# A change to a kernel

A Trainium2 kernel in raw Bass. Each change is traced through the code before it is run; then its result is given, and at the end why.

## The inputs

The reference program's inputs, by name, type and shape:

~~~text
L0_attn_a_x: float32 [8, 512, 128]
L0_attn_a_W_in: float32 [128, 128]
L0_attn_a_Kx: float32 [64, 1, 3]
L0_attn_a_Kz: float32 [64, 1, 3]
L0_attn_a_W_xproj: float32 [24, 64]
L0_attn_a_W_dt: float32 [64, 8]
L0_attn_a_b_dt: float32 [64]
L0_attn_a_A_log: float32 [64, 8]
L0_attn_a_D: float32 [64]
L0_attn_a_W_out: float32 [128, 128]
L0_attn_b_Wq: float32 [128, 128]
L0_attn_b_bq: float32 [128]
L0_attn_b_Wk: float32 [128, 128]
L0_attn_b_bk: float32 [128]
L0_attn_b_Wv: float32 [128, 128]
L0_attn_b_bv: float32 [128]
L0_attn_b_Wo: float32 [128, 128]
L0_attn_b_bo: float32 [128]
L0_ffn_w_router: float32 [128, 8]
L0_ffn_w_gating: float32 [128, 8]
L0_ffn_w_gate: float32 [8, 128, 512]
L0_ffn_w_up: float32 [8, 128, 512]
L0_ffn_w_down: float32 [8, 512, 128]
~~~

## The kernel

This version passes the check below. Parts that the changes do not touch are left out, as marked.

~~~python
import contextlib
import numpy as np
import concourse.bass as bass
from concourse import mybir
from concourse.alu_op_type import AluOpType as ALU
F32 = mybir.dt.float32
F32R = mybir.dt.float32r
ACT = mybir.ActivationFunctionType
AX = mybir.AxisListType.X
B, L, D = 8, 512, 128
P = 128
TT = L // P
INNER, DSTATE, DTRANK = 64, 8, 8
KT = INNER * DSTATE // P
HEADS, HD = 16, 8
CHUNK, LEFT = 10, 25
QT = 100
NQT = -(-L // QT)
KW = QT + LEFT + 1
E, F = 8, 512
NCH = E * F // P
CPE = F // P
LAG = 4
HH_SSM, HH_ATT = (0, 2), (0, 1, 2, 3)
FORM_ATT = "tanh"
HEAD_ATT = 28
EPS = 1e-5
NEG = -1e30
_COLS = {}
DBG = {}
def _layout():
    at = 0
    for name, n in (("w_bc", 16), ("w_dtx", 128), ("w_dt", 128), ("w_q", 128), ("w_k", 128), ("w_v", 128),
                    ("w_in", 128), ("k_conv", 3),
                    ("b_dt", 1), ("a_log", KT), ("d_skip", 1), ("w_out_y", 128), ("w_out_z", 128),
                    ("w_route", 2 * E), ("b_q", 4), ("b_k", 4),
                    ("b_v", 128), ("w_o", 128), ("b_o", 128), ("ident", 128),
                    ("mask", KW), ("sel", E), ("lo_ssm", 1), ("lo_q", 1),
                    ("lo_k", 1)):
        _COLS[name] = (at, n)
        at += n
    return at
NPACK = _layout()
NRAW = _COLS["w_in"][0]
def build(nc, x_d, pack_d, wg_d, wu_d, wd_d, out_d):
    ctx = contextlib.ExitStack()
    with ctx:
        def sb(name, shape, dt=F32):
            return ctx.enter_context(nc.sbuf_tensor(name, shape, dt))
        def sem(name):
            s = ctx.enter_context(nc.semaphore(name))
            sems.append(s)
            return s
        sems = []
        pack = sb("pack", [P, NPACK - NRAW])
        def pk(name):
            at, n = _COLS[name]
            return pack[:, at - NRAW:at - NRAW + n] if at >= NRAW else raw[:, at:at + n]
        sel = sb("sel", [32 + 2 * E, E], F32R)
        wg = [sb(f"w_gate_{v}", [P, NCH, P], F32R) for v in ("hi", "lo")]
# ... lines 61 to 64 left out
        wv = [sb(f"w_v_{v}", [P, P], F32R) for v in ("hi", "lo")]
        wbc = [sb(f"w_bc_{v}", [P, 2 * DSTATE, INNER], F32R) for v in ("hi", "lo")]
        wdt = [sb(f"w_dt_{v}", [P, P], F32R) for v in ("hi", "lo")]
        neg_a = sb("neg_a", [P, KT])
        bq_lo = sb("bq_lo", [P, 8])
        half = sb("half", [P, TT])
        x1 = sb("x1", [P, TT, D])
        x2 = sb("x2", [P, TT, D])
        x3 = sb("x3", [P, TT, D])
        ffn_out = sb("ffn_out", [P, L])
        fx = [sb(f"ffn_x{s}", [P, L]) for s in range(2)]
# ... lines 76 to 94 left out
        arena = sb("arena", [P, 9, L])
        xb2, zb, delta, tot, cv, sxT = (arena[:, i, :] for i in range(6))
        btile, ctile = arena[:, 6, :], arena[:, 7:9, :]
        dec = arena[:, 4:6, :]
# ... lines 99 to 101 left out
        NU = 8 * KW
# ... lines 103 to 106 left out
        o1 += NQT * HEADS * 9
        att = flat[:, o1:o1 + NQT * D].rearrange("p (t e) -> p t e", t=NQT)
        o1 += NQT * D
        attT = flat[:, 0:L]
# ... lines 111 to 113 left out
        XW = L + 2
# ... lines 115 to 120 left out
        pg = [ctx.enter_context(nc.psum_tensor(f"pg{i}", [P, L], F32)) for i in range(3)]
        pu = [ctx.enter_context(nc.psum_tensor(f"pu{i}", [P, L], F32)) for i in range(2)]
        pd = ctx.enter_context(nc.psum_tensor("pd", [P, L], F32))
        side_ps = [ctx.enter_context(nc.psum_tensor(f"ps{i}", [P, L], F32)) for i in range(2)]
# ... lines 125 to 128 left out
        gated = sem("gated")
        hh_done = {"act": sem("hh_act"), "dve": sem("hh_dve")}
        hl_done, down_done, ffn_ready = sem("hl_done"), sem("down_done"), sem("ffn_ready")
        mix_full, xe_done, xeh_done, xel_done = sem("mix_full"), sem("xe_done"), sem("xeh_done"), sem("xel_done")
# ... lines 133 to 135 left out
        fx_hi, fx_f32, fx_lo, route_exp, mix_ready = (sem("fx_hi"), sem("fx_f32"), sem("fx_lo"), sem("route_exp"),
                                                      sem("mix_ready"))
        silu_x, xs_m, xs_done = sem("silu_x"), sem("xs_m"), sem("xs_done")
        dt_soft, delta_done = sem("dt_soft"), sem("delta_done")
        bx_done, dec_exp, scan_done = sem("bx_done"), sem("dec_exp"), sem("scan_done")
# ... lines 141 to 145 left out
            def __init__(self, eng, s):
                self.eng, self.s, self.n = eng, s, 0
            def count(self, ins):
                self.n += 1
                ins.then_inc(self.s, 1)
            def wait(self):
                self.eng.wait_ge(self.s, self.n)
            def __call__(self, ins):
                self.count(ins)
                self.wait()
        class Banks:
            def __init__(self):
                self.n = {}
                self.sf = {}; self.sr = {}
            def take(self, pe, name):
                u = self.n[name] = len(self.n)
                self.sf[u] = DBG.get("pe")
                if u >= 2:
                    pe.wait_ge(bank_free[u % 2], u // 2)
                return side_ps[u % 2]
            def ps(self, name):
                return side_ps[self.n[name] % 2]
            def fill(self, ins, name):
                ins.then_inc(bank_full[self.n[name] % 2], 1)
            def wait(self, eng, name):
                u = self.n[name]
                eng.wait_ge(bank_full[u % 2], u // 2 + 1)
            def free(self, ins, name):
                self.sr[self.n[name]] = DBG.get("cur")
                ins.then_inc(bank_free[self.n[name] % 2], 1)
            def wait_free(self, eng, name):
                u = self.n[name]
                eng.wait_ge(bank_free[u % 2], u // 2 + 1)
        def split3(out, w, x_parts, first=True, last=True):
            nc.tensor.matmul(out, w[0], x_parts[0], start=first, stop=False)
            nc.tensor.matmul(out, w[0], x_parts[1], start=False, stop=False)
            return nc.tensor.matmul(out, w[1], x_parts[0], start=False, stop=last)
        def pairs(rows_d):
            return rows_d.rearrange("(i r) l d -> i r l d", r=2)
        def rows(x):
            return x[:, :, :].rearrange("p t d -> p (t d)")
# ... lines 187 to 190 left out
        def norm_dve(dve, link, kind, k, x, xn):
            stats, rstd_done, out = ln_sems[kind]
            for t in range(TT):
                link.count(nc.vector.bn_stats(bn6[:, t, :], x[:, t, :]))
            link.wait()
            for t in range(TT):
                nc.vector.bn_aggr(mv[:, t, :], bn6[:, t, :]).then_inc(stats, 1)
            yield 1
            dve.wait_ge(rstd_done, k + 1)
            for t in range(TT):
                nc.vector.tensor_scalar(xn[:, t, :], x[:, t, :], mv[:, t, 0:1], rstd[:, t:t + 1],
                                        ALU.subtract, ALU.mult).then_inc(out, 1)
        def norm_pool(pool, link, kind, k):
            stats, rstd_done, _ = ln_sems[kind]
            pool.wait_ge(stats, TT * (k + 1))
            link(nc.gpsimd.tensor_scalar(rstd[:, :], mv[:, :, 1], EPS, None, ALU.add))
            nc.gpsimd.tensor_tensor(rstd[:, :], rstd[:, :], half[:, :], ALU.pow).then_inc(rstd_done, 1)
        def norm_pe(pe, b, kind, k, name, xn):
            ps = b.take(pe, name)
            pe.wait_ge(ln_sems[kind][2], TT * (k + 1))
            for t in range(TT):
                last = nc.tensor.transpose(ps[:, t * P:(t + 1) * P], xn[:, t, :], ident)
            b.fill(last, name)
        class Finish:
            @staticmethod
            def programs():
                return dict(pe=Finish.pe, dve=Finish.dve)
            @staticmethod
            def pe(pe, link, b, ph, k):
                yield ph.o
                name = (ph, "fin")
                ps = b.take(pe, name)
                if not ph.first:
                    pe.wait_ge(ffn_ready, ph.m)
                for t in range(TT):
                    last = nc.tensor.transpose(ps[:, t * P:(t + 1) * P], ffn_out[:, t * P:(t + 1) * P], ident)
                b.fill(last, name)
            @staticmethod
            def dve(dve, link, b, ph, k):
                yield ph.o
                name, (src, dst) = (ph, "fin"), ph.fin
                b.wait(dve, name)
                b.free(nc.vector.tensor_tensor(rows(dst), b.ps(name)[:, :], rows(src), ALU.add), name)
                b.wait_free(dve, name)
        class Head:
            @staticmethod
            def programs():
                return dict(pe=Head.pe, act=Head.act, dve=Head.dve, pool=Head.pool)
            @staticmethod
            def at(ph):
                return ph.t_head
            @staticmethod
            def pe(pe, link, b, ph, k):
                t0, slot = ph.t_head, ph.slot
                yield t0 + 2
                norm_pe(pe, b, "ffn_ln", k, (ph, "ln2"), xn_arena)
                yield t0 + 4
                name = (ph, "route")
                ps = b.take(pe, name)
                pe.wait_ge(fx_f32, k + 1)
                for t in range(TT):
                    last = nc.tensor.matmul(ps[:, t * 2 * E:(t + 1) * 2 * E], fx[slot][:, t * P:(t + 1) * P],
                                            pk("w_route"), start=True, stop=True)
                b.fill(last, name)
                yield t0 + 7
                name = (ph, "mixT")
                ps = b.take(pe, name)
                pe.wait_ge(mix_ready, k + 1)
                for t in range(TT):
                    last = nc.tensor.transpose(ps[0:2 * E, t * P:(t + 1) * P], cwhl[:, t, :], ident)
                b.fill(last, name)
            @staticmethod
            def act(act, link, b, ph, k):
                t0, slot = ph.t_head, ph.slot
                yield t0 + 3
                b.wait(act, (ph, "ln2"))
                ps = b.ps((ph, "ln2"))
                nc.scalar.copy(fx[slot][:, :], ps[:, :]).then_inc(fx_f32, 1)
                nc.scalar.copy(fxh[slot][:, :], ps[:, :]).then_inc(fx_hi, 1)
                yield t0 + 5
                b.wait_free(act, (ph, "route"))
# ... lines 272 to 274 left out
                b.wait(act, (ph, "mixT"))
                b.free(nc.scalar.copy(cwT[slot], b.ps((ph, "mixT"))[0:2 * E, :]), (ph, "mixT"))
            @staticmethod
            def dve(dve, link, b, ph, k):
                t0, slot = ph.t_head, ph.slot
                yield t0
                for s in norm_dve(dve, link, "ffn_ln", k, ph.x_out, xn_arena):
                    yield t0 + s
                yield t0 + 4
                dve.wait_ge(fx_hi, k + 1)
                b.free(nc.vector.tensor_tensor(fxl[slot][:, :], b.ps((ph, "ln2"))[:, :],
                                               fxh[slot][:, :].bitcast(F32), ALU.subtract), (ph, "ln2"))
                yield t0 + 5
                name = (ph, "route")
# ... lines 289 to 310 left out
            def pool(pool, link, b, ph, k):
                yield ph.t_head
                norm_pool(pool, link, "ffn_ln", k)
        class Ssm:
            @staticmethod
            def programs():
                return dict(pe=Ssm.pe, act=Ssm.act, dve=Ssm.dve, pool=Ssm.pool)
            @staticmethod
            def pe(pe, link, b, ph, k0):
                yield 2
                norm_pe(pe, b, "ssm_ln", k0, (ph, "ln1"), xn_arena)
                yield 4
                ps = b.take(pe, (ph, "win"))
                b.wait_free(pe, (ph, "ln1"))
                b.fill(nc.tensor.matmul(ps[:, :], pk("w_in"), sxT, start=True, stop=True), (ph, "win"))
                yield 8
                pe.wait_ge(xs_done, k0 + 1)
                ps = b.take(pe, (ph, "dt"))
                for v in range(2):
                    last = nc.tensor.matmul(ps[:, :], wdt[v][:, :], xs, start=v == 0, stop=v == 1)
                b.fill(last, (ph, "dt"))
                for k in range(KT):
                    for w, name in ((0, (ph, "b", k)), (DSTATE, (ph, "c", k))):
                        yield 8 + 3 * k + (w > 0)
                        ps = b.take(pe, name)
                        for v in range(2):
                            last = nc.tensor.matmul(ps[:, :],
                                                    wbc[v][:, w + 2 * k:w + 2 * k + 2, :].rearrange("p a b -> p (a b)"),
                                                    xs, start=v == 0, stop=v == 1)
                        b.fill(last, name)
                yield 23
                ps = b.take(pe, (ph, "proj"))
                pe.wait_ge(y_done, KT * (k0 + 1))
                for t in range(TT):
                    out = ps[:, t * P:(t + 1) * P]
                    nc.tensor.matmul(out, tot[:, t * P:(t + 1) * P], pk("w_out_y"), start=True, stop=False)
                    last = nc.tensor.matmul(out, zb[0:INNER, t * P:(t + 1) * P], pk("w_out_z")[0:INNER, :],
                                            start=False, stop=True)
                b.fill(last, (ph, "proj"))
            @staticmethod
            def act(act, link, b, ph, k0):
                yield 3
                b.wait(act, (ph, "ln1"))
                b.free(nc.scalar.copy(sxT, b.ps((ph, "ln1"))[:, :]), (ph, "ln1"))
                yield 6
                b.wait_free(act, (ph, "win"))
                nc.scalar.activation(xb2[0:INNER, :], cv[0:INNER, :], ACT.Silu).then_inc(silu_x, 1)
                nc.scalar.activation(xb2[INNER:P, :], cv[0:INNER, :], ACT.Silu).then_inc(silu_x, 1)
                act.wait_ge(silu_x, 3 * k0 + 2)
                nc.scalar.activation(xsm, xb2, ACT.Copy, scale=pk("lo_ssm")).then_inc(xs_m, 1)
                yield 7
                nc.scalar.activation(zb[0:INNER, :], cv[INNER:P, :], ACT.Silu).then_inc(silu_x, 1)
                for k in range(KT):
                    yield 9 + 3 * k
                    if k >= 1:
                        act.wait_ge(scan_done, KT * k0 + k)
                    b.wait(act, (ph, "b", k))
                    b.free(nc.scalar.activation(btile, b.ps((ph, "b", k))[:, :], ACT.Tanh), (ph, "b", k))
                    if k >= 2:
                        act.wait_ge(y_done, KT * k0 + k - 1)
                    b.wait(act, (ph, "c", k))
                    b.free(nc.scalar.activation(ctile[:, k % 2, :], b.ps((ph, "c", k))[:, :], ACT.Tanh, scale=-1.0),
                           (ph, "c", k))
                    if k == 0:
                        yield 10
                        b.wait_free(act, (ph, "dt"))
                        link(nc.scalar.activation(delta, delta, ACT.Exp))
# ... lines 378 to 387 left out
            def dve(dve, link, b, ph, k0):
# ... lines 389 to 394 left out
                ps, kc = b.ps((ph, "win")), pk("k_conv")
                link(nc.vector.tensor_scalar(cv, ps[:, :], kc[:, 1:2], None, ALU.mult))
                link(nc.vector.scalar_tensor_tensor(cv[:, 1:L], ps[:, 0:L - 1], kc[:, 0:1], cv[:, 1:L], ALU.mult, ALU.add))
                b.free(nc.vector.scalar_tensor_tensor(cv[:, 0:L - 1], ps[:, 1:L], kc[:, 2:3], cv[:, 0:L - 1],
                                                      ALU.mult, ALU.add), (ph, "win"))
                yield 7
# ... lines 401 to 424 left out
                dve.wait_ge(res_loaded, 16 * (k0 + 1))
                b.free(nc.vector.tensor_tensor(rows(ph.x_out), b.ps((ph, "proj"))[:, :], rows(ph.x_out), ALU.add),
                       (ph, "proj"))
                b.wait_free(dve, (ph, "proj"))
# ... lines 429 to 446 left out
        class Pre:
            @staticmethod
            def programs():
                return dict(pe=Pre.pe, act=Pre.act, dve=Pre.dve, pool=Pre.pool)
            @staticmethod
            def pe(pe, link, b, ph, k):
                t0 = ph.t_pre
                yield t0 + 2
                norm_pe(pe, b, "att_ln", k, (ph, "ln3"), xn_out)
                for g in range(4):
                    yield t0 + 5 + g
                    if g == 0:
                        b.wait_free(pe, (ph, "ln3"))
                    for w, name in ((wq, (ph, "q", g)), (wk, (ph, "k", g))):
                        ps = b.take(pe, name)
                        wa = [w[v][:, g, :, :, :].rearrange("p a b c -> p (a b c)") for v in range(2)]
                        b.fill(split3(ps[:, :], wa, (axh[:, 0:L], axl[:, 0:L])), name)
            @staticmethod
            def act(act, link, b, ph, k):
                t0 = ph.t_pre
                yield t0 + 3
                b.wait(act, (ph, "ln3"))
                nc.scalar.copy(axh[:, 0:L], b.ps((ph, "ln3"))[:, :]).then_inc(x_hi, 1)
                for g in range(4):
                    yield t0 + 5 + g
                    for j, v in enumerate("qk"):
                        b.wait(act, (ph, v, g))
                        dst = q3[:, g, :] if v == "q" else k3[:, g, 0:L]
                        nc.scalar.activation(dst, b.ps((ph, v, g))[:, :], ACT.Identity,
                                             bias=bq_lo[:, 4 * j + g:4 * j + g + 1], scale=pk("lo_" + v)).then_inc(q_lo_m, 1)
            @staticmethod
            def dve(dve, link, b, ph, k):
                t0 = ph.t_pre
                yield t0
                for s in norm_dve(dve, link, "att_ln", k, x2, xn_out):
                    yield t0 + s
                yield t0 + 4
# ... lines 484 to 494 left out
            def pool(pool, link, b, ph, k):
                yield ph.t_pre
                norm_pool(pool, link, "att_ln", k)
        UNITS = [(i, p) for i in range(NQT) for p in range(2)]
        NUNIT = len(UNITS)
        def size(i):
            nq = min(QT, L - i * QT)
            left = LEFT if i else 0
            return nq, nq + left, i * QT - left, LEFT - left
        class Att:
            @staticmethod
            def programs():
                return dict(pe=Att.pe, act=Att.act, dve=Att.dve, pool=Att.pool)
            @staticmethod
            def at(ph, n):
                return ph.t_att + 1 + (n * PACE[0]) // PACE[1]
            @staticmethod
            def end(ph):
                return Att.at(ph, NUNIT - 1) + 3
            @staticmethod
            def pe(pe, link, b, ph, k):
                at = lambda n: Att.at(ph, n)
                for half_v in range(2):
                    yield ph.t_att
                    name = (ph, "v", half_v)
                    ps = b.take(pe, name)
                    for i in range(4 * half_v, min(NQT, 4 * half_v + 4)):
                        _, nk, k0, _ = size(i)
                        nke = nk + nk % 2
                        out = ps[0:nke, (i % 4) * P:(i % 4 + 1) * P]
                        xw = [a[:, k0:k0 + nke] for a in (axh, axl)]
                        nc.tensor.matmul(out, xw[0], wv[0][:, :], start=True, stop=False)
                        nc.tensor.matmul(out, xw[1], wv[0][:, :], start=False, stop=False)
                        last = nc.tensor.matmul(out, xw[0], wv[1][:, :], start=False, stop=True)
                    b.fill(last, name)
                def scores(n):
                    i, p = UNITS[n]
                    nq, nk, k0, _ = size(i)
                    nke = nk + nk % 2
                    for rr in range(2):
                        r, name = 2 * p + rr, (ph, "s", n, rr)
                        ps = b.take(pe, name)
                        for g in range(4):
                            last = nc.tensor.matmul(ps[0:nq, g * KW:g * KW + nke],
                                                    q3[32 * r:32 * r + 32, g, i * QT:i * QT + nq],
                                                    k3[32 * r:32 * r + 32, g, k0:k0 + nke], start=True, stop=True)
                        b.fill(last, name)
                yield at(0)
                if ph.m > 0 or ph.pre:
                    b.wait_free(pe, ph.pre_ends[0])
                    b.wait_free(pe, ph.pre_ends[1])
                scores(0)
                for n in range(NUNIT):
                    i, p = UNITS[n]
                    nq, nk, _, _ = size(i)
                    if n + 1 < NUNIT:
                        yield at(n + 1)
                        scores(n + 1)
                    yield at(n) + 3
                    pe.wait_ge(s_exp, NUNIT * k + n + 1)
                    for rr in range(2):
                        name = (ph, "t", n, rr)
                        ps = b.take(pe, name)
                        for g in range(4):
                            last = nc.tensor.transpose(ps[0:nk, g * QT:g * QT + nq], s_u[n % 2][0:nq, rr, g, 0:nk],
                                                       ident[0:nq, 0:nq])
                        b.fill(last, name)
                    yield at(n) + 3.5
                    name = (ph, "o", n)
                    ps = b.take(pe, name)
                    b.wait_free(pe, (ph, "t", n, 0))
                    b.wait_free(pe, (ph, "t", n, 1))
                    if n == 0:
                        b.wait_free(pe, (ph, "v", 1))
                    for rr in range(2):
                        for g in range(4):
                            h = 4 * g + 2 * p + rr
                            last = nc.tensor.matmul(ps[0:nq, (rr * 4 + g) * 9:(rr * 4 + g + 1) * 9],
                                                    pt_u[0:nk, rr, g, 0:nq], v_t[0:nk, i, h, :], start=True, stop=True)
                    b.fill(last, name)
                yield Att.end(ph) + 1
                ps = b.take(pe, (ph, "attT"))
                b.wait_free(pe, (ph, "o", NUNIT - 1))
                for i in range(NQT):
                    nq = size(i)[0]
                    last = nc.tensor.transpose(ps[:, i * QT:i * QT + nq], att[0:nq, i, :], ident[0:nq, 0:nq])
                b.fill(last, (ph, "attT"))
                yield Att.end(ph) + 2
                ps = b.take(pe, (ph, "proj"))
                b.wait_free(pe, (ph, "attT"))
                for t in range(TT):
                    last = nc.tensor.matmul(ps[:, t * P:(t + 1) * P], attT[:, t * P:(t + 1) * P], pk("w_o"),
                                            start=True, stop=True)
                b.fill(last, (ph, "proj"))
            @staticmethod
            def act(act, link, b, ph, k):
                at = lambda n: Att.at(ph, n)
                for n in range(NUNIT):
                    i, p = UNITS[n]
                    nq, nk, _, _ = size(i)
                    yield at(n) + 2
                    act.wait_ge(s_sub, NUNIT * k + n + 1)
                    u = s_u[n % 2][0:nq, :, :, 0:nk]
                    nc.scalar.activation(u, u, ACT.Exp, scale=float(HD) ** -0.5).then_inc(s_exp, 1)
                    yield at(n) + 3
                    if n >= 1:
                        b.wait(act, (ph, "o", n - 1))
                    for rr in range(2):
                        name = (ph, "t", n, rr)
                        b.wait(act, name)
                        ps = b.ps(name)[0:nk, 0:4 * QT].rearrange("p (g q) -> p g q", g=4)[:, :, 0:nq]
                        b.free(nc.scalar.copy(pt_u[0:nk, rr, :, 0:nq], ps), name)
                yield Att.end(ph) + 1
                b.wait(act, (ph, "attT"))
                b.free(nc.scalar.copy(attT, b.ps((ph, "attT"))[:, :]), (ph, "attT"))
            @staticmethod
            def dve(dve, link, b, ph, k):
                at = lambda n: Att.at(ph, n)
                yield ph.t_att
                link(nc.vector.memset(v_t[:, :, :, HD:HD + 1], 1.0))
                for half_v in range(2):
                    b.wait(dve, (ph, "v", half_v))
                    lo, hi = 4 * half_v, min(NQT, 4 * half_v + 4)
                    for i in range(lo, hi):
# ... lines 619 to 625 left out
                        else:
                            link.count(ins)
                def masked(n):
                    i, p = UNITS[n]
                    nq, nk, _, m0 = size(i)
                    mask = pk("mask")[:, m0:m0 + nk]
                    if n >= 2:
                        b.wait(dve, (ph, "t", n - 2, 1))
                    for rr in range(2):
                        name = (ph, "s", n, rr)
                        b.wait(dve, name)
                        ps = b.ps(name)[0:nq, 0:4 * KW].rearrange("p (g k) -> p g k", g=4)[:, :, 0:nk]
                        b.free(nc.vector.tensor_tensor(s_u[n % 2][0:nq, rr, :, 0:nk], ps,
                                                       mask[0:nq, :].unsqueeze(1).broadcast_to([nq, 4, nk]), ALU.add),
                               name)
                    b.wait_free(dve, (ph, "s", n, 0))
                    b.wait_free(dve, (ph, "s", n, 1))
                    if n >= 1:
                        dve.wait_ge(s_sub, NUNIT * k + n)
                    nc.vector.reduce_max(smax[0:nq, :, :], s_u[n % 2][0:nq, :, :, 0:nk], AX).then_inc(s_max, 1)
                def normalised(n):
                    i, p = UNITS[n]
                    nq = size(i)[0]
                    name = (ph, "o", n)
                    b.wait(dve, name)
                    ps = b.ps(name)[0:nq, 0:72].rearrange("p (r g e) -> p r g e", r=2, g=4)
                    link(nc.vector.reciprocal(rinv[0:nq, :, :], ps[:, :, :, HD]))
                    b.free(nc.vector.tensor_tensor(
                        att[0:nq, i, :].rearrange("p (g r e) -> p r g e", g=4, r=4)[:, 2 * p:2 * p + 2, :, :],
                        ps[:, :, :, 0:HD], rinv[0:nq, :, :].unsqueeze(3).broadcast_to([nq, 2, 4, HD]), ALU.mult), name)
                yield at(0)
                masked(0)
                for n in range(NUNIT):
                    if n + 1 < NUNIT:
                        yield at(n + 1)
                        masked(n + 1)
                    yield at(n) + 3.5
                    normalised(n)
                yield Att.end(ph) + 2
                b.wait(dve, (ph, "proj"))
                dve.wait_ge(x2_bias, k + 1)
                if ph.store is not None:
                    dve.wait_ge(stored, 16 * ph.store_n)
                b.free(nc.vector.tensor_tensor(rows(ph.x_out), b.ps((ph, "proj"))[:, :], rows(x2), ALU.add), (ph, "proj"))
                b.wait_free(dve, (ph, "proj"))
            @staticmethod
            def pool(pool, link, b, ph, k):
                yield ph.t_att
                if ph.pre:
                    pool.wait_ge(ln_sems["att_ln"][2], TT * ph.pre_n)
                nc.gpsimd.tensor_tensor(x2[:, :, :], x2[:, :, :], pk("b_o").unsqueeze(1).broadcast_to([P, TT, D]),
                                        ALU.add).then_inc(x2_bias, 1)
                for n in range(NUNIT):
                    i, p = UNITS[n]
                    nq, nk, _, _ = size(i)
                    yield Att.at(ph, n)
                    pool.wait_ge(s_max, NUNIT * k + n + 1)
                    for rr in range(2):
                        u = s_u[n % 2][0:nq, rr, :, 0:nk]
                        ins = nc.gpsimd.tensor_tensor(u, u, smax[0:nq, rr, :].unsqueeze(2).broadcast_to([nq, 4, nk]),
                                                      ALU.subtract)
                        if rr == 0:
                            link(ins)
                        else:
                            ins.then_inc(s_sub, 1)
        PACE = (2, 1)
        class Phase:
            def __init__(self, main=None, fin=None, ssm=False, pre=False, att=False, slot=0, x_out=None,
                         load=None, store=None, form="silu", hh_act=(), t_pre=0, t_att=0, t_head=0):
                self.main, self.fin, self.ssm, self.pre, self.att = main, fin, ssm, pre, att
                self.slot, self.x_out, self.load, self.store = slot, x_out, load, store
                self.form, self.hh_act = form, hh_act
                self.t_pre, self.t_att, self.t_head = t_pre, t_att, t_head
            def stages(self):
                out = []
                for on, cls, k in ((self.fin, Finish, 0), (self.ssm, Ssm, self.ssm_n), (self.pre, Pre, self.pre_n - 1),
                                   (self.att, Att, self.att_n), (self.x_out is not None, Head, self.head_n)):
                    if on:
                        out.append((cls, k))
                return out
        def run_block(phases, setup=False):
            b = Banks()
            counts = dict(ssm=0, pre=0, att=0, head=0, store=0)
            for m, ph in enumerate(phases):
                ph.m, ph.first, ph.o = m, m == 0, 0 if m == 0 else 5
                ph.ssm_n, ph.att_n, ph.head_n = counts["ssm"], counts["att"], counts["head"]
                counts["ssm"] += ph.ssm
                counts["pre"] += ph.pre
                counts["att"] += ph.att
                counts["head"] += ph.x_out is not None
                counts["store"] += ph.store is not None
                ph.pre_n, ph.store_n = counts["pre"], counts["store"]
                owner = ph if ph.pre else phases[m - 1]
                ph.pre_ends = ((owner, "q", 3), (owner, "k", 3))
            mains = [ph for ph in phases if ph.main is not None]
            assert mains == phases[:len(mains)]
            NC = NCH * len(mains)
# ... lines 723 to 730 left out
            def of(c):
                return phases[c // NCH]
            def hh_eng(c):
                return "act" if c % 4 in of(c).hh_act else "dve"
            def hh_count(c):
                return sum(hh_eng(x) == hh_eng(c) for x in range(c + 1))
            def reads(c):
                n = sum(of(x).form == of(c).form for x in range(c + 1))
                return (gate_done, c + 1) if of(c).form == "silu" else (gated, n)
            def w_part(j, v):
                return (wg, wu, wd)[j // E][v][:, CPE * (j % E):CPE * (j % E + 1), :].rearrange("p a b -> p (a b)")
            def interleave(engine, eng, link, steps):
                streams = []
                def place(ph, slot):
                    return NCH * ph.m + (min(slot, NCH - 1) if ph.m < len(phases) - 1 else slot)
                for ph in phases:
                    for cls, k in ph.stages():
                        if engine in cls.programs():
                            gen = cls.programs()[engine](eng, link, b, ph, k)
                            streams.append([place(ph, next(gen)), ph, gen])
                def run(c):
                    DBG["cur"] = c; DBG[engine] = c
                    while streams:
                        first = min(streams, key=lambda s: s[0])
                        if first[0] > c:
                            return
                        slot = next(first[2], None)
                        if slot is None:
                            streams.remove(first)
                        else:
                            first[0] = max(first[0], place(first[1], slot))
                for c, step in enumerate(steps):
                    rest = step()
                    for _ in rest or ():
                        run(c)
                    run(c + 0.5)
                run(10 ** 6)
            with nc.Block() as block:
                @block.tensor
                def _(pe):
                    def gate_bank(use):
                        n = ring[use]
                        if n >= 3:
                            kind, x = uses[n - 3]
                            if kind == "g":
                                pe.wait_ge(*reads(x))
                            else:
                                pe.wait_ge(xe_done, x + 1)
                        return pg[n % 3]
                    def mix(e):
                        main = of(CPE * e).main
                        ps = gate_bank(("mix", e))
                        if e % E == 0 and e > 0:
                            b.wait_free(pe, (phases[e // E - 1], "mixT"))
                        nc.tensor.matmul(ps[:, :], sel[32 * main:32 * main + 2 * E, e % E:e % E + 1].broadcast_to([2 * E, P]),
                                         cwT[main], start=True, stop=True).then_inc(mix_full, 1)
                    def chunk(c):
                        if c < NC:
                            main = of(c).main
                            if c % NCH == 0 and c:
                                b.wait_free(pe, (phases[c // NCH - 1], "ln2"))
                            ps = gate_bank(("g", c))
                            split3(ps[:, :], [w[:, c % NCH, :] for w in wg], (fxh[main][:, :], fxl[main][:, :])).then_inc(g_full, 1)
                        for e in (c // CPE, c // CPE + 1):
                            if ("mix", e) in ring and ((c == CPE * e and e % E == 0) or (c == CPE * e - 2 and e % E)):
# ... lines 796 to 807 left out
                        if 0 <= d < NC:
# ... lines 809 to 811 left out
                            split3(pd[:, :], [w[:, d % NCH, :] for w in wd], (hh_b[:, d % 3, :], hl_b[:, d % 3, :]),
                                   first=d % NCH == 0, last=d % NCH == NCH - 1).then_inc(down_done, 1)
                    if setup:
                        pe.wait_ge(packed, 32)
                        nc.tensor.matmul(pg[0][:, 0:P], pk("w_dtx")[0:DTRANK, :], pk("w_dt")[0:DTRANK, :],
                                         start=True, stop=True).then_inc(wdt_full, 1)
                        pe.wait_ge(w_small, 1)
                    interleave("pe", pe, None, [lambda c=c: chunk(c) for c in range(steps_n)])
                @block.sync
                def _(sp):
# ... lines 822 to 824 left out
                    for m, ph in enumerate(phases):
                        if ph.load is not None:
                            src = pairs(x_d)[ph.load[0]][ph.load[1]].rearrange("(t p) d -> p t d", p=P)
                            if m:
                                b.wait(sp, (phases[m - 1], "proj"))
                            sp.dma_start(x_raw, src).then_inc(raw_loaded, 16)
                            if ph.fin:
                                b.wait_free(sp, (ph, "fin"))
                            sp.dma_start(ph.x_out[:, :, :], src).then_inc(res_loaded, 16)
                        if setup:
                            for j in range(3 * E):
# ... lines 836 to 842 left out
                        if ph.store is not None:
                            b.wait_free(sp, (ph, "fin"))
                            sp.dma_start(pairs(out_d)[ph.store[0]][ph.store[1]].rearrange("(t p) d -> p t d", p=P), ph.fin[1][:, :, :]).then_inc(stored, 16)
                    if counts["store"]:
                        sp.wait_ge(stored, 16 * counts["store"])
                @block.scalar
                def _(act):
                    link = Chain(act, act_step)
                    def chunk(c):
                        if (c - LAG) % NCH == 0 and c >= NCH:
                            out_of(c // NCH - 1)
                        if c < NC:
# ... lines 855 to 857 left out
                            ps = pg[ring[("g", c)] % 3]
                            if of(c).form == "silu":
                                nc.scalar.activation(h_b[:, c % 3, :], ps[:, :], ACT.Silu).then_inc(gate_done, 1)
                            else:
                                nc.scalar.activation(h_b[:, c % 3, :], ps[:, :], ACT.Tanh, scale=0.5).then_inc(gate_done, 1)
# ... lines 863 to 874 left out
                    def out_of(m):
                        act.wait_ge(down_done, NCH * (m + 1))
                        if phases[m].fin:
                            b.wait(act, (phases[m], "fin"))
                        scale = 1.0 if phases[m].form == "silu" else 0.5
                        nc.scalar.mul(ffn_out[:, :], pd[:, :], scale).then_inc(ffn_ready, 1)
                    def split_w(j):
                        act.wait_ge(w_loaded[j % 3], 16 * (j // 3 + 1))
                        nc.scalar.copy(w_part(j, 0), h_b[:, j % 3, :]).then_inc(w_hi, 1)
# ... lines 884 to 890 left out
                def _(dve):
                    link = Chain(dve, dve_step)
                    def expert_in(e):
                        dve.wait_ge(mix_full, e + 1)
                        if e >= 1:
                            dve.wait_ge(xel_done, e)
                        nc.vector.tensor_tensor(xe[:, :], pg[ring[("mix", e)] % 3][:, :], fx[of(CPE * e).main][:, :],
                                                ALU.mult).then_inc(xe_done, 1)
                    def chunk(c):
                        d = c - 1
                        if 0 <= d < NC:
                            h = h_b[:, d % 3, :]
                            dve.wait_ge(gate_done, d + 1)
                            if of(d).form == "tanh":
                                nc.vector.scalar_tensor_tensor(h, h, 1.0, pg[ring[("g", d)] % 3][:, :], ALU.add,
                                                               ALU.mult).then_inc(gated, 1)
# ... lines 907 to 918 left out
                    def split_w(j):
                        dve.wait_ge(w_hi, j + 1)
                        nc.vector.tensor_tensor(w_part(j, 1), h_b[:, j % 3, :], w_part(j, 0).bitcast(F32),
                                                ALU.subtract).then_inc(w_lo, 1)
                    def small_weights():
                        def both(dst, src):
                            link(nc.vector.tensor_copy(dst[0], src))
                            link(nc.vector.tensor_tensor(dst[1], src, dst[0].bitcast(F32), ALU.subtract))
# ... lines 927 to 934 left out
                        both([w[:, :] for w in wv], pk("w_v"))
                        both([w[:, :, :] for w in wbc], pk("w_bc").unsqueeze(2).broadcast_to([P, 2 * DSTATE, INNER]))
                        link(nc.vector.tensor_copy(sel[:, :], pk("sel")[0:32 + 2 * E, :]))
                        dve.wait_ge(wdt_full, 1)
# ... lines 939 to 953 left out
                    def chunk(c):
                        if c % CPE == 3 and (c + 1) % NCH and c < NC or c < NC and c % NCH == 0:
                            e = c // CPE if c % NCH == 0 else c // CPE + 1
                            pool.wait_ge(xeh_done, e + 1)
                            nc.gpsimd.tensor_tensor(xel[:, e % 2, :], xe[:, :], xeh[:, e % 2, :].bitcast(F32),
                                                    ALU.subtract).then_inc(xel_done, 1)
                        d = c - 2
                        if 0 <= d < NC:
                            pool.wait_ge(hh_done[hh_eng(d)], hh_count(d))
                            nc.gpsimd.tensor_tensor(hl_b[:, d % 3, :], h_b[:, d % 3, :], hh_b[:, d % 3, :].bitcast(F32),
                                                    ALU.subtract).then_inc(hl_done, 1)
                    if setup:
                        link(nc.gpsimd.memset(half[:, :], -0.5))
                        for buf in (axh[:, L:XW], axl[:, L:XW], k3[:, :, L:XW]):
                            link(nc.gpsimd.memset(buf.bitcast(F32), 0.0))
                    interleave("pool", pool, link, [lambda c=c: chunk(c) for c in range(steps_n)])
            for name, u in b.n.items():
                if u >= 2 and b.sr[u - 2] is not None and b.sr[u - 2] > b.sf[u]:
                    print("BANK", name[1:], "at", b.sf[u], "old read at", b.sr[u - 2], [n[1:] for n, v in b.n.items() if v == u - 2])
            nc.all_engine_barrier()
            nums = sorted(s.num for s in sems)
            nc.gpsimd.sem_clear(range(nums[0], nums[-1] + 1))
            nc.all_engine_barrier()
        T_SSM, T_ATT = dict(t_head=24), dict(t_att=0, t_head=HEAD_ATT)
        def ssm_phase(load):
            return Phase(main=0, fin=(x1, x2), ssm=True, pre=True, slot=1, x_out=x1, load=load, t_pre=16,
                         hh_act=HH_SSM, **T_SSM)
        def att_phase(store):
            return Phase(main=1, fin=(x3, x3), att=True, slot=0, x_out=x3, store=store, hh_act=HH_ATT, form=FORM_ATT,
                         **T_ATT)
        run_block([Phase(ssm=True, slot=0, x_out=x2, load=(0, 0), **T_SSM)], setup=True)
        run_block([Phase(main=0, ssm=True, slot=1, x_out=x1, load=(0, 1), hh_act=HH_SSM, **T_SSM),
                   Phase(main=1, fin=(x2, x2), pre=True, att=True, slot=0, x_out=x3, t_pre=6, t_att=15, t_head=HEAD_ATT + 15,
                         hh_act=HH_ATT, form=FORM_ATT)])
        with nc.Fori(0, B // 2 - 1) as j:
            run_block([ssm_phase((j + 1, 0)), att_phase((j, 0)), ssm_phase((j + 1, 1)), att_phase((j, 1))])
        run_block([Phase(main=0, fin=(x1, x2), pre=True, att=True, slot=1, x_out=x1, t_pre=1, t_att=10, t_head=HEAD_ATT + 10,
                         hh_act=HH_ATT, form=FORM_ATT),
                   Phase(main=1, fin=(x3, x3), store=(B // 2 - 1, 0))])
        run_block([Phase(fin=(x1, x1), store=(B // 2 - 1, 1))])
def _pack(w):
    out = np.zeros((P, NPACK), np.float32)
    def put(name, a):
        at, n = _COLS[name]
        a = np.asarray(a)
        out[:a.shape[0], at:at + a.shape[1]] = a
    a_ = "L0_attn_a_"
    b_ = "L0_attn_b_"
    w_x = w[a_ + "W_xproj"]
    put("w_in", w[a_ + "W_in"].T)
    put("w_bc", np.concatenate([w_x[DTRANK:].T] * 2, 0))
    put("w_dtx", np.concatenate([w_x[:DTRANK]] * 2, 1))
    put("w_dt", np.concatenate([w[a_ + "W_dt"].T] * 2, 1))
    put("k_conv", np.concatenate([w[a_ + "Kx"][:, 0, :], w[a_ + "Kz"][:, 0, :]], 0))
    put("b_dt", np.concatenate([w[a_ + "b_dt"]] * 2)[:, None])
    put("a_log", w[a_ + "A_log"].reshape(INNER, KT, 2).transpose(2, 0, 1).reshape(P, KT))
    put("d_skip", w[a_ + "D"][:, None])
    w_out = w[a_ + "W_out"].T
    put("w_out_y", np.concatenate([w_out[:INNER]] * 2, 0))
    put("w_out_z", w_out[INNER:])
    put("w_route", np.concatenate([w["L0_ffn_w_router"], w["L0_ffn_w_gating"]], 1))
    put("w_q", w[b_ + "Wq"].T)
# ... lines 1016 to 1026 left out
    put("sel", np.concatenate([np.eye(E)] * 6, 0))
    put("lo_ssm", (np.arange(P) >= INNER)[:, None])
    copy = np.arange(P) // HD % 4
    put("lo_q", (copy >= 2)[:, None])
    put("lo_k", (copy % 2 == 1)[:, None])
    return out
def kernel(**inputs):
    import concourse.bacc as bacc
    from concourse.bass_utils import run_bass_kernel_spmd as run
    w = {k: np.asarray(v) for k, v in inputs.items()}
    arrays = {"x": w["L0_attn_a_x"], "pack": _pack(w), "w_gate": w["L0_ffn_w_gate"],
              "w_up": w["L0_ffn_w_up"], "w_down": w["L0_ffn_w_down"]}
    nc = bacc.Bacc("TRN2", target_bir_lowering=False, num_devices=1)
    aps = [nc.dram_tensor("in_" + n, a.shape, F32, kind="ExternalInput").ap() for n, a in arrays.items()]
    out = nc.dram_tensor("out", (B, L, D), F32, kind="ExternalOutput").ap()
    build(nc, *aps, out)
    r = run(nc, [{"in_" + n: np.ascontiguousarray(a) for n, a in arrays.items()}], core_ids=[0])
    return r.results[0]["out"]
~~~

## The check

Each version is built for the chip and then run in the instruction-level simulator with its race detector on. The run must end, and the outputs must be finite and agree with the reference within bounds. A version can fail by a data race, a semaphore race, a deadlock, NaN or inf, wrong values, a read of memory that it has not written, or a refusal by the build. The simulator fills memory that was never written with NaN and refuses most reads of bytes that still belong to an earlier tile. The race detector takes semaphore waits and drains, with what follows from them, as order. Queue order serves between TensorE's matmuls and transposes, except in the row-tile case below; on another engine it does not order a compute instruction's write after an earlier compute instruction's read, whatever the distance. It also counts as data races, when nothing orders them, two engines on one PSUM bank and 32-partition quadrant, reads included; two matmuls from different row tiles of one tiling mode into one bank and quadrant; and two Pool instructions in which different Q7 cores both read or both write the same 16 partitions, the cores being counted from each operand's start partition. A wait on an engine's compute instruction covers its earlier compute instructions. Most reads of SBUF or PSUM bytes last written under another tensor's name are refused, padding included.

## Change 1, to the kernel above

~~~diff
--- before.py
+++ after.py
@@ -21,9 +21,9 @@
 NCH = E * F // P
 CPE = F // P
 LAG = 4
-HH_SSM, HH_ATT = (0, 2), (0, 1, 2, 3)
-FORM_ATT = "tanh"
-HEAD_ATT = 28
+HH_SSM, HH_ATT = (0, 1, 2, 3), (0, 1, 2, 3)
+FORM_SSM, FORM_ATT = "tanh", "tanh"
+PACE = 2
 EPS = 1e-5
 NEG = -1e30
 _COLS = {}
@@ -356,10 +356,9 @@
                 b.wait_free(act, (ph, "win"))
                 nc.scalar.activation(xb2[0:INNER, :], cv[0:INNER, :], ACT.Silu).then_inc(silu_x, 1)
                 nc.scalar.activation(xb2[INNER:P, :], cv[0:INNER, :], ACT.Silu).then_inc(silu_x, 1)
+                nc.scalar.activation(zb[0:INNER, :], cv[INNER:P, :], ACT.Silu).then_inc(silu_x, 1)
                 act.wait_ge(silu_x, 3 * k0 + 2)
                 nc.scalar.activation(xsm, xb2, ACT.Copy, scale=pk("lo_ssm")).then_inc(xs_m, 1)
-                yield 7
-                nc.scalar.activation(zb[0:INNER, :], cv[INNER:P, :], ACT.Silu).then_inc(silu_x, 1)
                 for k in range(KT):
                     yield 9 + 3 * k
                     if k >= 1:
@@ -507,10 +506,10 @@
                 return dict(pe=Att.pe, act=Att.act, dve=Att.dve, pool=Att.pool)
             @staticmethod
             def at(ph, n):
-                return ph.t_att + 1 + (n * PACE[0]) // PACE[1]
+                return ph.t_att + 1 + n * PACE
             @staticmethod
             def end(ph):
-                return Att.at(ph, NUNIT - 1) + 3
+                return Att.at(ph, NUNIT + 1)
             @staticmethod
             def pe(pe, link, b, ph, k):
                 at = lambda n: Att.at(ph, n)
@@ -550,7 +549,7 @@
                     if n + 1 < NUNIT:
                         yield at(n + 1)
                         scores(n + 1)
-                    yield at(n) + 3
+                    yield at(n + 2) - 0.5
                     pe.wait_ge(s_exp, NUNIT * k + n + 1)
                     for rr in range(2):
                         name = (ph, "t", n, rr)
@@ -559,7 +558,7 @@
                             last = nc.tensor.transpose(ps[0:nk, g * QT:g * QT + nq], s_u[n % 2][0:nq, rr, g, 0:nk],
                                                        ident[0:nq, 0:nq])
                         b.fill(last, name)
-                    yield at(n) + 3.5
+                    yield at(n + 2)
                     name = (ph, "o", n)
                     ps = b.take(pe, name)
                     b.wait_free(pe, (ph, "t", n, 0))
@@ -592,11 +591,11 @@
                 for n in range(NUNIT):
                     i, p = UNITS[n]
                     nq, nk, _, _ = size(i)
-                    yield at(n) + 2
+                    yield at(n + 1)
                     act.wait_ge(s_sub, NUNIT * k + n + 1)
                     u = s_u[n % 2][0:nq, :, :, 0:nk]
                     nc.scalar.activation(u, u, ACT.Exp, scale=float(HD) ** -0.5).then_inc(s_exp, 1)
-                    yield at(n) + 3
+                    yield at(n + 2) - 0.5
                     if n >= 1:
                         b.wait(act, (ph, "o", n - 1))
                     for rr in range(2):
@@ -653,14 +652,12 @@
                     b.free(nc.vector.tensor_tensor(
                         att[0:nq, i, :].rearrange("p (g r e) -> p r g e", g=4, r=4)[:, 2 * p:2 * p + 2, :, :],
                         ps[:, :, :, 0:HD], rinv[0:nq, :, :].unsqueeze(3).broadcast_to([nq, 2, 4, HD]), ALU.mult), name)
-                yield at(0)
-                masked(0)
-                for n in range(NUNIT):
-                    if n + 1 < NUNIT:
-                        yield at(n + 1)
-                        masked(n + 1)
-                    yield at(n) + 3.5
-                    normalised(n)
+                for n in range(NUNIT + 2):
+                    yield at(n)
+                    if n >= 2:
+                        normalised(n - 2)
+                    if n < NUNIT:
+                        masked(n)
                 yield Att.end(ph) + 2
                 b.wait(dve, (ph, "proj"))
                 dve.wait_ge(x2_bias, k + 1)
@@ -678,7 +675,7 @@
                 for n in range(NUNIT):
                     i, p = UNITS[n]
                     nq, nk, _, _ = size(i)
-                    yield Att.at(ph, n)
+                    yield Att.at(ph, n) + 0.5
                     pool.wait_ge(s_max, NUNIT * k + n + 1)
                     for rr in range(2):
                         u = s_u[n % 2][0:nq, rr, :, 0:nk]
@@ -688,7 +685,6 @@
                             link(ins)
                         else:
                             ins.then_inc(s_sub, 1)
-        PACE = (2, 1)
         class Phase:
             def __init__(self, main=None, fin=None, ssm=False, pre=False, att=False, slot=0, x_out=None,
                          load=None, store=None, form="silu", hh_act=(), t_pre=0, t_att=0, t_head=0):
@@ -696,6 +692,8 @@
                 self.slot, self.x_out, self.load, self.store = slot, x_out, load, store
                 self.form, self.hh_act = form, hh_act
                 self.t_pre, self.t_att, self.t_head = t_pre, t_att, t_head
+                if att:
+                    self.t_head = Att.end(self) + 2
             def stages(self):
                 out = []
                 for on, cls, k in ((self.fin, Finish, 0), (self.ssm, Ssm, self.ssm_n), (self.pre, Pre, self.pre_n - 1),
@@ -754,6 +752,7 @@
                         first = min(streams, key=lambda s: s[0])
                         if first[0] > c:
                             return
+                        DBG["cur"] = first[0]; DBG[engine] = first[0]
                         slot = next(first[2], None)
                         if slot is None:
                             streams.remove(first)
@@ -974,20 +973,20 @@
             nums = sorted(s.num for s in sems)
             nc.gpsimd.sem_clear(range(nums[0], nums[-1] + 1))
             nc.all_engine_barrier()
-        T_SSM, T_ATT = dict(t_head=24), dict(t_att=0, t_head=HEAD_ATT)
+        T_SSM, T_ATT = dict(t_head=24), dict(t_att=0, t_head=24)
         def ssm_phase(load):
             return Phase(main=0, fin=(x1, x2), ssm=True, pre=True, slot=1, x_out=x1, load=load, t_pre=16,
-                         hh_act=HH_SSM, **T_SSM)
+                         hh_act=HH_SSM, form=FORM_SSM, **T_SSM)
         def att_phase(store):
             return Phase(main=1, fin=(x3, x3), att=True, slot=0, x_out=x3, store=store, hh_act=HH_ATT, form=FORM_ATT,
                          **T_ATT)
         run_block([Phase(ssm=True, slot=0, x_out=x2, load=(0, 0), **T_SSM)], setup=True)
-        run_block([Phase(main=0, ssm=True, slot=1, x_out=x1, load=(0, 1), hh_act=HH_SSM, **T_SSM),
-                   Phase(main=1, fin=(x2, x2), pre=True, att=True, slot=0, x_out=x3, t_pre=6, t_att=15, t_head=HEAD_ATT + 15,
+        run_block([Phase(main=0, ssm=True, slot=1, x_out=x1, load=(0, 1), hh_act=HH_SSM, form=FORM_SSM, **T_SSM),
+                   Phase(main=1, fin=(x2, x2), pre=True, att=True, slot=0, x_out=x3, t_pre=6, t_att=15, t_head=42,
                          hh_act=HH_ATT, form=FORM_ATT)])
         with nc.Fori(0, B // 2 - 1) as j:
             run_block([ssm_phase((j + 1, 0)), att_phase((j, 0)), ssm_phase((j + 1, 1)), att_phase((j, 1))])
-        run_block([Phase(main=0, fin=(x1, x2), pre=True, att=True, slot=1, x_out=x1, t_pre=1, t_att=10, t_head=HEAD_ATT + 10,
+        run_block([Phase(main=0, fin=(x1, x2), pre=True, att=True, slot=1, x_out=x1, t_pre=1, t_att=10, t_head=37,
                          hh_act=HH_ATT, form=FORM_ATT),
                    Phase(main=1, fin=(x3, x3), store=(B // 2 - 1, 0))])
         run_block([Phase(fin=(x1, x1), store=(B // 2 - 1, 1))])
~~~

### Trace

1. The hunks, in order.
   - Constants: `HH_SSM` becomes all four residues, `FORM_SSM = "tanh"` is added, `HEAD_ATT` goes, `PACE = 2` becomes global.
   - `Ssm.act`: the `zb` Silu moves ahead of the `silu_x` wait and of `xsm`; `yield 7` goes.
   - `Att.at`, `Att.end`: same pace, end moved.
   - `Att.pe`, `Att.act`: slots of transposes, `"o"` matmuls and `pt_u` copies.
   - `Att.dve`: loop rewritten around `masked` and `normalised`.
   - `Att.pool`: half a slot later; the local `PACE` tuple goes.
   - `Phase.__init__`: `t_head` derived from `Att.end`.
   - `run`: DBG bookkeeping.
   - Phases: `form=FORM_SSM` passed, literal `t_head` values.

2. `zb` Silu, semaphore. With k0=0 the order on ACT is xb2 low (1), xb2 high (2), zb (3), then `act.wait_ge(silu_x, 3 * k0 + 2)`. Can the third increment stand in for the second? All three come from ACT, whose queue the Trainium skill's PSUM page calls strict FIFO, and the check lets a wait on an instruction cover its earlier ones. Value 2 therefore means both xb2 halves. At k0=1 the wait is 5 and the base is 3, since three increments occur per pass as before.

3. `zb` Silu, memory. It reads `cv[INNER:P]`, whose last write precedes the `"win"` free; `b.wait_free(act, (ph, "win"))` stands before all three Silus. Was anything lost with the `yield 7`? Within `Ssm.act`, only ACT's own `silu_x` wait and `xsm` lay between. Older readers of the `zb` bytes, such as the previous projection matmul, lie behind the DVE `(ph, "proj")` waits and the later `"ln1"`/`"win"` chain, which the xb2 write also needs. Later `dec` overlaps `cv` (arena 4:6). A DVE wait on `xs_m` now also covers the zb read, because zb is earlier on ACT than `xsm`; order is gained. The count that means zb done is still 3*k0+3.

4. SSM FFN in tanh form: values. ACT writes tanh(g/2), DVE forms `(h + 1) * g`, and `out_of` uses 0.5 for a non-silu form. Then 0.5*g*(1+tanh(g/2)) equals silu(g). The scale is chosen per `phases[m]`, so the final block's second phase, which stays silu, keeps 1.0.

5. SSM FFN: pg banks. `reads(c)` now gives `(gated, n)`. DVE reads pg after `gate_done >= d+1`, so ACT's read of the same bank is over. PE reuses a bank after `gated`, which follows both reads. In the loop every phase is tanh, so n = c+1. In the last block the count runs to 32, then the silu phase uses `gate_done` c+1; ACT increments `gate_done` in both forms, so that count holds.

6. Can the longer pg hold close a cycle? Without a mix, g(c) waits `gated` of c-3, issued in DVE step c-2. With a mix issued after g(c) (c=4e-2), the mix waits g(c-2) (at c % NCH = 2, the previous mix's `xe_done` instead), g(c+1) waits g(c-1), and g(c+2) waits g(c), issued in DVE step c+1. Each is earlier than the requesting PE step. DVE side work before that step has slots below it and needs PE and ACT slots no later. No cycle appears from printed lines.

7. `HH_SSM` all on ACT. `hh_eng(c)` is "act" for all 32 chunks, and `hh_count` recounts from the same function. Pool waits `hh_done[hh_eng(d)]` with that count. The ACT and DVE hi-copy lines are left out; both forms and both engines are driven by these functions. Even chunks of the SSM phase already had ACT waiting for the product; odd ones now do too. ACT side slot 9+3k waits `scan_done` from earlier DVE slots, so no wait turns forward as far as printed.

8. Attention slots. NQT=6, NUNIT=12, `at(n)` = t_att+1+2n as before. `end` goes from t+26 to t+27. PE order: s0, s1, t0, o0, s2, t1, o1, ..., s11, t10, o10, t11, o11. That is the former program order; only slots move (t at +3.5, o at +4).

9. DVE loop by hand. n=0: masked(0); n=1: masked(1); n=2: normalised(0), masked(2); n=11: normalised(9), masked(11); n=12: normalised(10); n=13: normalised(11). The old loop also gave m0, m1, n0, m2, n1. Bank chain: t0a, t0b, o0, s2a, s2b. s2b needs o0 freed, by normalised(0), which precedes masked(2); t1a needs s2a freed by masked(2). `masked(2)` still waits `(ph, "t", 0, 1)` before overwriting `s_u[0]`.

10. Does `Finish` at slot 5 now collide? Formerly o0 sat at 4.5, ahead of fin. Now o0 and normalised(0) both sit at 5. `min` takes the first equal stream, and `Finish` is listed before `Att`, so PE takes t0a, t0b, fin, o0, s2a, and DVE runs fin, normalised(0), masked(2). The engines agree. fin needs t0a freed by ACT's copies at 4.5 and `ffn_ready` from ACT's step-4 `out_of`, which precedes those copies. s2a needs fin freed, already behind on DVE. Closed by the matching tie-break.

11. ACT and Pool. ACT: exp0 at 3, copies t0 at 4.5, exp1 at 5, copies t1 at 6.5 after `"o"` 0 issued at PE slot 5. Order unchanged, so `pt_u` keeps its `(ph, "o", n - 1)` guard. Pool at `at(n)+0.5` still precedes ACT at `at(n+1)`; `run(c + 0.5)` admits half slots.

12. Head. `t_head` = end+2 = t+29, equal to the projection's slot. `Att` is listed before `Head`, so DVE adds the projection into `x_out` before `norm_dve` reads it. In the loop PE's ln2, route and mixT all clamp to 31, behind xn at DVE slot 30. Pool blocks at 29 after hl of chunk 27; PE projection at 29 does not need a later hl as far as the dependency direction shows. For the last block t_att=10, so `at(10)` = 31 and everything later clamps to 31; `Att` finishes before `Head` on each engine. Head was already at 38, clamped, in that tanh phase. Phase 2 of the second block is last and unclamped: t_head becomes 44 despite the 42 passed.

13. Names. `Att.end(self)` runs after `self.t_att` is set; NUNIT and the global `PACE` exist. `HEAD_ATT` has no printed use left. DBG values only feed a print comparison, and `DBG["pe"]` is set before any `take`, since every program yields first.

14. Weighing. No step produced a fault. The riskiest new access is PE's fin taking a bank ahead of `"o"` 0; it closes with the same tie order in DVE's `Finish` and the rewritten loop. The earlier zb write closes on `b.wait_free(act, (ph, "win"))`. What remains open is a deadlock through left-out FFN lines in the SSM phase. The forecast is a pass.

Verdict before the run: it passes the check (chance of passing: 80 in 100).

### Result

The version passed the check.

## Why change 1 passed

A near version read memory that it had not written, or went out of bounds:

~~~text
RuntimeError: Attempt to read data for sbuf tensor x3 (id: 29) accessed memory that's uninitialized
~~~

From that version to this one (the hunks that bear on the fault; 6 others are left out):

~~~diff
--- before.py
+++ after.py
@@ -22,7 +22,7 @@
 CPE = F // P
 LAG = 4
-HH_SSM, HH_ATT = (0, 2), (0, 1, 2, 3)
-FORM_ATT = "tanh"
-HEAD_ATT = 28
+HH_SSM, HH_ATT = (0, 1, 2, 3), (0, 1, 2, 3)
+FORM_SSM, FORM_ATT = "tanh", "tanh"
+PACE = 2
 EPS = 1e-5
 NEG = -1e30
@@ -508,8 +507,8 @@
             @staticmethod
             def at(ph, n):
-                return ph.t_att + 1 + (n * PACE[0]) // PACE[1]
+                return ph.t_att + 1 + n * PACE
             @staticmethod
             def end(ph):
-                return Att.at(ph, NUNIT - 1) + 4
+                return Att.at(ph, NUNIT + 1)
             @staticmethod
             def pe(pe, link, b, ph, k):
@@ -695,4 +693,6 @@
                 self.form, self.hh_act = form, hh_act
                 self.t_pre, self.t_att, self.t_head = t_pre, t_att, t_head
+                if att:
+                    self.t_head = Att.end(self) + 2
             def stages(self):
                 out = []
@@ -974,18 +974,18 @@
             nc.gpsimd.sem_clear(range(nums[0], nums[-1] + 1))
             nc.all_engine_barrier()
-        T_SSM, T_ATT = dict(t_head=24), dict(t_att=0, t_head=HEAD_ATT)
+        T_SSM, T_ATT = dict(t_head=24), dict(t_att=0, t_head=24)
         def ssm_phase(load):
             return Phase(main=0, fin=(x1, x2), ssm=True, pre=True, slot=1, x_out=x1, load=load, t_pre=16,
-                         hh_act=HH_SSM, **T_SSM)
+                         hh_act=HH_SSM, form=FORM_SSM, **T_SSM)
         def att_phase(store):
             return Phase(main=1, fin=(x3, x3), att=True, slot=0, x_out=x3, store=store, hh_act=HH_ATT, form=FORM_ATT,
                          **T_ATT)
         run_block([Phase(ssm=True, slot=0, x_out=x2, load=(0, 0), **T_SSM)], setup=True)
-        run_block([Phase(main=0, ssm=True, slot=1, x_out=x1, load=(0, 1), hh_act=HH_SSM, **T_SSM),
-                   Phase(main=1, fin=(x2, x2), pre=True, att=True, slot=0, x_out=x3, t_pre=6, t_att=15, t_head=HEAD_ATT + 15,
+        run_block([Phase(main=0, ssm=True, slot=1, x_out=x1, load=(0, 1), hh_act=HH_SSM, form=FORM_SSM, **T_SSM),
+                   Phase(main=1, fin=(x2, x2), pre=True, att=True, slot=0, x_out=x3, t_pre=6, t_att=15, t_head=42,
                          hh_act=HH_ATT, form=FORM_ATT)])
         with nc.Fori(0, B // 2 - 1) as j:
             run_block([ssm_phase((j + 1, 0)), att_phase((j, 0)), ssm_phase((j + 1, 1)), att_phase((j, 1))])
-        run_block([Phase(main=0, fin=(x1, x2), pre=True, att=True, slot=1, x_out=x1, t_pre=1, t_att=10, t_head=HEAD_ATT + 10,
+        run_block([Phase(main=0, fin=(x1, x2), pre=True, att=True, slot=1, x_out=x1, t_pre=1, t_att=10, t_head=37,
                          hh_act=HH_ATT, form=FORM_ATT),
                    Phase(main=1, fin=(x3, x3), store=(B // 2 - 1, 0))])
~~~

The easiest place to break is the head's first read of the attention output. In the second block `t_att=15`, so `Att.end` is at(13) = 16 + 26 = 42. DVE adds the projection into `x3` at `yield Att.end(ph) + 2`, slot 44. `Head.dve` reads `ph.x_out` through `bn_stats` from slot `t_head`.

`self.t_head = Att.end(self) + 2` makes that 44 too, replacing the 42 passed. On a tie, `min` takes the first stream, and `stages` lists `Att` before `Head`; the add comes first, and `b.wait_free(dve, (ph, "proj"))` waits for it.

The near version had `Att.at(ph, NUNIT - 1) + 4`, also 42, but `t_head=HEAD_ATT + 15` = 43. DVE therefore emitted the head's `bn_stats` on `x3` one slot before its first write, which is the uninitialized `x3` in the message. The message does not name the reader; `bn_stats` is the likely one. The old kernel was safe because its end was 41 and its add and head both fell at 43.

The deciding rule comes from the code: smallest slot first, ties by list order. That memory never written is refused comes from the check and the message.

On a chip. No chip run of this version is shown, and a pass in the simulator leaves that open.

The trace in hindsight. The forecast was right. Step 12 decided it: head and projection share slot t+29, `Att` is listed before `Head`, and 44 overrides the 42 passed. Step 14 ranked the `Finish` tie as riskiest, while the near run failed at the place step 12 closed.

Step 12 is false in one detail: "In the loop PE's ln2, route and mixT all clamp to 31". That holds for the loop's second phase; the fourth is last in its block, and `place` leaves it at 31, 33 and 36. The order still holds.

Steps 3, 6 and 7 rested partly on left-out lines. The pass settles step 14's doubt about a deadlock in the SSM phase, in the simulator only.

To carry over. When a change moves the end of one slot-scheduled stage, recompute the start slot of the stage that reads its output, for every phase with its own offset, and check on a tie which stream is listed first.
